# A change to a kernel

A Trainium2 kernel in Tile. Each change is traced through the code before it is run; then its result is given, and at the end why.

## The inputs

From the reference program:

~~~python
kernel_name = 'mk_conv_preact_d4_conv_nhwc192_1dd14b'
~~~

The reference program's inputs, by name, type and shape:

~~~text
x: float32 [8, 56, 56, 192]
L0_conv_p_w: float32 [576, 192]
L0_conv_p_b: float32 [576]
L0_conv_q_w: float32 [576, 192]
L0_conv_q_b: float32 [576]
L0_conv_v_w: float32 [576, 192]
L0_conv_v_b: float32 [576]
L0_conv_o_w: float32 [192, 576]
L0_conv_o_b: float32 [192]
L0_conv_slope: float32 [1, 576]
L0_conv_t1_w0: float32 [32, 1]
L0_conv_t1_b0: float32 [32]
L0_conv_t1_ws: float32 [3, 32, 32]
L0_conv_t1_bs: float32 [3, 32]
L0_conv_t1_wo: float32 [576, 32]
L0_conv_t1_bo: float32 [576]
L0_conv_t2_w0: float32 [32, 1]
L0_conv_t2_b0: float32 [32]
L0_conv_t2_ws: float32 [3, 32, 32]
L0_conv_t2_bs: float32 [3, 32]
L0_conv_t2_wo: float32 [576, 32]
L0_conv_t2_bo: float32 [576]
L1_conv_gamma: float32 [192]
L1_conv_beta: float32 [192]
L1_conv_w_qkv: float32 [192, 576]
L1_conv_b_qkv: float32 [576]
L1_conv_rel_table: float32 [169, 6]
L1_conv_w_proj: float32 [192, 192]
L1_conv_b_proj: float32 [192]
L1_conv_mask_matrix: float32 [64, 49, 49]
L2_conv_W_in: float32 [192, 384]
L2_conv_b_in: float32 [384]
L2_conv_conv_w: float32 [384, 1, 3, 3]
L2_conv_ln_g: float32 [384]
L2_conv_ln_b: float32 [384]
L2_conv_W_out: float32 [384, 192]
L2_conv_b_out: float32 [192]
L3_conv_dw_kernel: float32 [7, 7, 1, 192]
L3_conv_dw_bias: float32 [192]
L3_conv_ln_gamma: float32 [192]
L3_conv_ln_beta: float32 [192]
L3_conv_w0: float32 [192, 768]
L3_conv_b0: float32 [768]
L3_conv_w1: float32 [768, 192]
L3_conv_b1: float32 [192]
L3_conv_gamma: float32 [192]
~~~

## The kernel

This version passes the check below. Parts that the changes do not touch are left out, as marked.

~~~python
from contextlib import ExitStack
import numpy as np
import concourse.bass as bass
import concourse.tile as tile
from concourse import mybir
from concourse.masks import make_identity
from concourse._compat import with_exitstack
F32 = mybir.dt.float32
AF = mybir.ActivationFunctionType
ALU = mybir.AluOpType
AX = mybir.AxisListType
PSUM = bass.MemoryType.PSUM
DRAM = bass.MemoryType.DRAM
B, H, W, C = 8, 56, 56, 192
NT = H * W
HC = 96
TT = 392
NTT = NT // TT
# ... lines 19 to 24 stand in the diff
NPAIR = H // 2
NB = NPAIR + 3
ZP = 2 * W + 1
WS = 64
OP = 2 * WS
BAND = 4 * OP
BL = BAND + 56
CG = 16
NH = NT // 2
# ... lines 34 to 40 stand in the diff
    ("g3", 3), ("be3", 3), ("b0", 6), ("b1", 3), ("ls", 3),
]
VOFF = {}
NV = 0
for _n, _k in _VECS:
    VOFF[_n] = NV
    NV += _k
def _reversed(ap):
    dims = [list(d) for d in ap.ap]
    step, num = dims[-1]
    return bass.AP(ap.tensor, ap.offset + (num - 1) * step, dims[:-1] + [[-step, num]])
@with_exitstack
def kernel_body(ctx: ExitStack, tc: tile.TileContext, a: dict, out: bass.AP):
# ... lines 54 to 83 stand in the diff
    ident = const.tile([128, 128], F32, name="ident")
    make_identity(nc, ident)
    ones = const.tile([128, 128], F32, name="ones")
    nc.gpsimd.memset(ones, 1.0)
    mean192 = const.tile([HC, HC], F32, name="mean192")
    nc.gpsimd.memset(mean192, 1.0 / C)
    mean384 = const.tile([128, 128], F32, name="mean384")
    nc.gpsimd.memset(mean384, 1.0 / C2)
    eps5 = const.tile([128, 1], F32, name="eps5")
# ... lines 93 to 106 stand in the diff
    ones_d = dram.tile([1, nimg * CG * NB], F32, name="ones_d")
    xd = [dram.tile([C, NT], F32, name=f"xd{b}") for b in range(nimg)]
    def gn_stats(x, pool, psum):
        st = pool.tile([HC, 2, NTT, 6], F32, name="gn_st")
        mv = pool.tile([HC, 2, 2], F32, name="gn_mv")
        for k in range(2):
            for t in range(NTT):
                nc.vector.bn_stats(st[:, k, t, :], x[:, k, bass.ts(t, TT)])
            nc.vector.bn_aggr(mv[:, k, :], st[:, k].rearrange("p t s -> p (t s)"))
        gm = psum.tile([HC, 2], F32, name="gn_ps", tag="gn_ps", bufs=1)
        nc.tensor.matmul(gm, gmat, mv[:, :, 0], start=True, stop=True)
        mean = pool.tile([HC, 2], F32, name="gn_mean")
        nc.vector.tensor_copy(mean, gm)
        d = pool.tile([HC, 2], F32, name="gn_d")
        nc.vector.tensor_tensor(d, mv[:, :, 0], mean, ALU.subtract)
        nc.vector.tensor_tensor(d, d, d, ALU.mult)
        nc.vector.tensor_tensor(d, d, mv[:, :, 1], ALU.add)
        gv = psum.tile([HC, 2], F32, name="gn_ps2", tag="gn_ps", bufs=1)
        nc.tensor.matmul(gv, gmat, d, start=True, stop=True)
        sc = pool.tile([HC, 2], F32, name="gn_sc")
        nc.scalar.activation(sc, gv, AF.Sqrt, bias=eps5[0:HC])
        nc.vector.reciprocal(sc, sc)
# ... lines 129 to 134 stand in the diff
            g, j = divmod(t, 2)
            xs = X[:, :, bass.ts(t, TT)]
            mp = psum.tile([P, TT], F32, name="ln_mean", tag="ln_b", bufs=2)
            for k in range(NC):
                nc.tensor.matmul(mp, mean_w, X[:, k, bass.ts(t, TT)], start=(k == 0), stop=(k == NC - 1))
            nc.vector.tensor_tensor(xs, xs, mp.unsqueeze(1).to_broadcast([P, NC, TT]), ALU.subtract)
            sq = pool.tile([P, NC, TT], F32, name="ln_sq", bufs=2)
            nc.scalar.activation(sq, xs, AF.Square)
            for k in range(NC):
                nc.tensor.matmul(
                    vps[32 * g:32 * g + 32, j, 0:TT], mean_w[:, 0:32], sq[:, k, :],
                    start=(k == 0), stop=(k == NC - 1),
                )
        rs = pool.tile([128, 2, TT], F32, name="ln_rs", bufs=1)
        nc.scalar.activation(rs, vps[:, :, 0:TT], AF.Sqrt, bias=eps)
        nc.vector.reciprocal(rs, rs)
        for t in range(NTT):
            g, j = divmod(t, 2)
            xs = X[:, :, bass.ts(t, TT)]
            bp = psum.tile([P, TT], F32, name="ln_rstd", tag="ln_b", bufs=2)
            nc.tensor.matmul(
# ... lines 156 to 164 stand in the diff
            nc.sync.dma_start(wsT, a["wsT"])
            woT = pool.tile([32, 2, D1], F32, name="woT", bufs=1)
            nc.sync.dma_start(woT, a["woT"])
            so = VOFF["slope"]
            pw = pool.tile([128, 5, 56], F32, name="pw", bufs=1)
            nc.vector.memset(pw[:, :, 0:1], 1.0)
            sl = pw[:, :, 1]
            nc.vector.tensor_scalar(sl, vecs[:, so:so + 5], 0.0, 1.0, ALU.max, ALU.min)
            nc.vector.tensor_scalar(sl, sl, 1.0 - 0.95, 0.95, ALU.mult, ALU.add)
            k = 1
            while k < 55:
                n = min(k, 55 - k)
                nc.vector.tensor_tensor(
                    pw[:, :, k + 1:k + 1 + n], pw[:, :, 1:1 + n],
                    pw[:, :, k:k + 1].to_broadcast([128, 5, n]), ALU.mult,
                )
                k += n
            dec = pool.tile([128, 5, 111], F32, name="dec", bufs=1)
            nc.vector.tensor_copy(dec[:, :, 55:111], pw)
            nc.vector.tensor_copy(_reversed(dec[:, :, 0:55]), pw[:, :, 1:56])
            for i in range(2):
                m = f"m{i + 1}_"
                h = pool.tile([32, 111], F32, name="h")
# ... lines 188 to 194 stand in the diff
                nc.vector.tensor_scalar_max(h, h, 0.0)
# ... lines 196 to 202 stand in the diff
                    )
                    nc.sync.dma_start(coef[i, d0:d0 + M, :], co[0:M, c, :])
                for s in range(NSUB):
# ... lines 206 to 217 stand in the diff
            tab = a["rel"]
            for i in range(7):
                for h in range(HEADS):
                    nc.gpsimd.dma_start(
                        raw[7 * i:7 * i + 7, h].rearrange("p (i j) -> p i j", i=7),
                        bass.AP(tab.tensor, tab.offset + 13 * i + 169 * h, [[1, 7], [13, 7], [1, 7]]),
# ... lines 224 to 230 stand in the diff
            mask = a["mask"].rearrange("(g q r) n m -> g r n q m", q=4, r=2)
            for g in range(8):
                mk = pool.tile([128, 4, WN], F32, name="mk")
                nc.gpsimd.memset(mk, 0.0)
                for r in range(2):
                    nc.gpsimd.dma_start(mk[64 * r:64 * r + WN], mask[g, r])
                bm = pool.tile([128, 3, 4, 2, WN], F32, name="bmt")
                for h in range(HEADS):
                    nc.vector.tensor_tensor(
# ... lines 240 to 329 stand in the diff
            xn = big.tile([HC, 2, NT], F32, tag="big", name=f"xn1_{b}")
            with tc.tile_pool(name=f"l1a_{b}", bufs=2, space=PSUM) as psum:
                sc, sh = gn_stats(x, pool, psum)
                for k in range(2):
                    nc.vector.tensor_scalar(xn[:, k], x[:, k], sc[:, k:k + 1], sh[:, k:k + 1], ALU.mult, ALU.add)
                center_and_scale(xn, HC, 2, mean192, eps5[:, 0:1], pool, psum)
            psum = st.enter_context(tc.tile_pool(name=f"l1p_{b}", bufs=2, space=PSUM))
            S = psum.tile([128, 3, 512], F32, name="S", bufs=1)
            nc.vector.memset(S, 0.0)
            xv = xn.rearrange("p k (h w) -> p k h w", w=W)
            xo = x.rearrange("p k (h w) -> p k h w", w=W)
            def rolled(g):
                rows = [(0, 7, 7 * g + 3)] if g < 7 else [(0, 4, 52), (4, 7, 0)]
                for r0, r1, s0 in rows:
                    yield slice(r0, r1), slice(s0, s0 + r1 - r0), slice(0, 53), slice(3, 56)
                    yield slice(r0, r1), slice(s0, s0 + r1 - r0), slice(53, 56), slice(0, 3)
            for g in range(8):
                bm = pool.tile([128, 3, 8 * WN], F32, name="bm")
                nc.sync.dma_start(bm.rearrange("p a b -> p (a b)"), bmask[g])
                xr = pool.tile([HC, 2, 8, 7, 7], F32, name="xr")
                for k in range(2):
                    for dr, sr, dcol, scol in rolled(g):
# ... lines 352 to 359 left out
                        for dst, src in parts:
# ... lines 361 to 366 left out
                for m in range(2):
                    for which, dst in ((0, q), (1, kk)):
                        ps = psum.tile([HC, TT], F32, name="mm", tag="mm")
# ... lines 370 to 378 left out
                for w2 in range(4):
                    ps = psum.tile([WN, 2, C], F32, name="mmv", tag="mm")
# ... lines 381 to 388 left out
                for w in range(8):
                    cs = slice(WN * w, WN * w + WN)
# ... lines 391 to 410 left out
                for i in range(6):
                    tp = psum.tile([WN, 4, 128], F32, name="et_ps", tag="et")
# ... lines 413 to 432 left out
                for k in range(2):
                    ps = psum.tile([HC, 7, W], F32, name="pr", tag="mm")
# ... lines 435 to 440 left out
                    for dr, sr, dcol, scol in rolled(g):
                        xs = xo[:, k, sr, scol]
# ... lines 443 to 445 left out
    def layer2(x, b):
        with ExitStack() as st:
            pool = st.enter_context(tc.tile_pool(name=f"l2_{b}", bufs=1))
            psum = st.enter_context(tc.tile_pool(name=f"l2p_{b}", bufs=2, space=PSUM))
            sc, sh = gn_stats(x, pool, psum)
            xn = big.tile([HC, 2, NT], F32, tag="big", name=f"xn2_{b}")
# ... lines 452 to 458 left out
            for m in range(3):
# ... lines 460 to 464 left out
                for t in range(NTT):
                    ps = psum.tile([128, 7, W], F32, name="pin", tag="pj")
# ... lines 467 to 500 left out
            with tc.tile_pool(name=f"l2n_{b}", bufs=1) as lp:
                center_and_scale(mixed, 128, 3, mean384, eps5[:, 0:1], lp, psum)
            for t in range(NTT):
# ... lines 504 to 506 left out
                for k in range(2):
                    ps = psum.tile([HC, TT], F32, name="po2", tag="pj")
# ... lines 509 to 513 left out
                    xs = x[:, k, bass.ts(t, TT)]
                    nc.vector.scalar_tensor_tensor(xs, ps, vec("b_out", k, HC), xs, ALU.add, ALU.add)
    def layer3_in(x, b):
        with ExitStack() as st:
            pool = st.enter_context(tc.tile_pool(name=f"l3_{b}", bufs=2))
            psum = st.enter_context(tc.tile_pool(name=f"l3p_{b}", bufs=2, space=PSUM))
            nc.sync.dma_start(xd[b].rearrange("(k p) n -> p k n", p=HC), x)
            sc, sh = gn_stats(x, pool, psum)
            zp = pool.tile([HC, 2, NT + 2 * W], F32, name="zp", bufs=1)
            nc.gpsimd.memset(zp[:, :, 0:W], 0.0)
            nc.gpsimd.memset(zp[:, :, W + NT:], 0.0)
            for k in range(2):
                nc.vector.tensor_scalar(
                    zp[:, k, W:W + NT], x[:, k], sc[:, k:k + 1], sh[:, k:k + 1], ALU.mult, ALU.add
                )
            zt = pool.tile([2 * W, C, NB], F32, name="zt")
            nc.gpsimd.memset(zt[:, :, 0:1], 0.0)
            nc.gpsimd.memset(zt[:, :, NB - 1:NB], 0.0)
            for g, b0 in enumerate(range(0, NPAIR + 1, 4)):
                n = min(4, NPAIR + 1 - b0)
                tp = psum.tile([2 * W, 2, 512], F32, name="zps")
                for i in range(n):
                    for k in range(2):
                        t0 = 2 * W * (b0 + i)
                        nc.tensor.transpose(
                            tp[:, i // 2, C * (i % 2) + HC * k:C * (i % 2) + HC * (k + 1)],
                            zp[:, k, t0:t0 + 2 * W], ident[0:HC, 0:HC],
                        )
                if n == 4:
                    src = tp[:, :, 0:2 * C].rearrange("p j (i c) -> p c j i", i=2)
                    dst = zt[:, :, 1 + b0:5 + b0].rearrange("p c (j i) -> p c j i", i=2)
                else:
                    src, dst = tp[:, 0, 0:C], zt[:, :, 1 + b0]
                if g % 2 == 0:
                    nc.vector.tensor_copy(dst, src)
                else:
                    nc.scalar.copy(dst, src)
            nc.sync.dma_start(zd[b], zt)
    def convolve():
        band, row = a["band"], a["band_b"]
        with ExitStack() as st:
            pool = st.enter_context(tc.tile_pool(name="cv", bufs=2))
            psum = st.enter_context(tc.tile_pool(name="cvp", bufs=3, space=PSUM))
            for g in range(C // CG):
                cs = slice(g * CG, g * CG + CG)
                wt = pool.tile([ZP, CG, BAND], F32, name="wt")
                for r in range(2):
                    nc.sync.dma_start(
                        wt[r * W:(r + 1) * W],
                        bass.AP(band.tensor, band.offset + (2 * g * CG + r) * BL, [[1, W], [2 * BL, CG], [1, BAND]]),
                    )
                nc.sync.dma_start(wt[2 * W:ZP].rearrange("p c n -> p (c n)"), row[g:g + 1])
                zc = pool.tile([ZP, nimg, CG, NB], F32, name="zc")
                for b in range(nimg):
                    nc.sync.dma_start(zc[0:2 * W, b], zd[b][:, cs])
                nc.sync.dma_start(zc[2 * W:ZP].rearrange("p b c n -> p (b c n)"), ones_d)
                yc = pool.tile([OP, nimg, CG, NPAIR], F32, name="yc")
                for c4 in range(0, CG, 4):
                    ps = psum.tile([OP, 2, 512], F32, name="cps")
                    for i in range(4):
                        dst = ps[:, i // 2, 256 * (i % 2):256 * (i % 2) + nimg * NPAIR]
                        for q in range(4):
                            nc.tensor.matmul(
                                dst.rearrange("p (b n) -> p b n", n=NPAIR),
# ... lines 578 to 580 left out
                    for j in range(2):
                        src = ps[:, j].rearrange("p (i z) -> p i z", i=2)[:, :, 0:nimg * NPAIR]
                        src = src.rearrange("p i (b n) -> p b i n", n=NPAIR)
                        dst = yc[:, :, c4 + 2 * j:c4 + 2 * j + 2]
                        if j == 0:
                            nc.vector.tensor_copy(dst, src)
                        else:
                            nc.scalar.copy(dst, src)
                for b in range(nimg):
                    nc.sync.dma_start(yd[b][:, cs], yc[:, b])
# ... lines 591 to 601 stand in the diff
        mean = pool.tile([OP, NPAIR], F32, name="mean3")
        nc.vector.tensor_tensor(mean, st[:, :, 1], st[:, :, 4], ALU.add)
        d = pool.tile([OP, NPAIR], F32, name="d3")
        nc.vector.tensor_tensor(d, st[:, :, 1], st[:, :, 4], ALU.subtract)
        nc.vector.tensor_tensor(d, d, d, ALU.mult)
        var = pool.tile([OP, NPAIR], F32, name="var3")
        nc.vector.tensor_tensor(var, st[:, :, 2], st[:, :, 5], ALU.add)
        nc.vector.tensor_scalar(var, var, 1.0 / C, None, ALU.mult)
        nc.vector.scalar_tensor_tensor(var, d, 0.25, var, ALU.mult, ALU.add)
        rs = pool.tile([OP, NPAIR], F32, name="rs3")
        nc.scalar.activation(rs, var, AF.Sqrt, bias=eps6[0:OP])
        nc.vector.reciprocal(rs, rs)
        mr = pool.tile([OP, NPAIR], F32, name="mr3")
        nc.vector.scalar_tensor_tensor(mr, mean, -0.5, rs, ALU.mult, ALU.mult)
        y = pool.tile([128, 3, NH], F32, name="y3")
        for i0 in range(0, PH, 4):
            ni = min(4, PH - i0)
            yt = pool.tile([OP, 4, 3, 2, 64], F32, name="yt3")
            for i in range(ni):
                for s in range(2):
                    n = PH * s + i0 + i
                    nc.vector.tensor_scalar(
                        yt[:, i, :, s], yl[:, :, n].rearrange("p (j c) -> p j c", j=3),
                        rs[:, n:n + 1], mr[:, n:n + 1], ALU.mult, ALU.add,
                    )
            for j in range(3):
                tp = psum.tile([128, 4, OP], F32, name="tp3")
                for i in range(ni):
                    nc.tensor.transpose(
                        tp[:, i], yt[:, i, j].rearrange("p s c -> p (s c)"), ident[0:OP, 0:OP]
                    )
                src = tp[:, 0:ni].rearrange("p i (s w) -> p i s w", s=2)
                dims = [list(z) for z in src.ap]
                src = bass.AP(
                    src.tensor, src.offset + OP - 1,
                    [dims[0], dims[1], [-dims[2][0], 2], [-dims[3][0], W]],
                )
                dst = y[:, j, 2 * W * i0:2 * W * (i0 + ni)].rearrange("p (i s w) -> p i s w", s=2, w=W)
                nc.scalar.activation(dst, src, AF.Identity, bias=vec("be3", j), scale=vec("g3", j))
        for t in range(NTH):
            ts = bass.ts(t, TT)
            hid = pool.tile([128, 6, 2, TT], F32, name="hid")
            for m in range(6):
                ps = psum.tile([128, 2, 512], F32, name="ph")
                for j in range(3):
                    for s in range(2):
                        nc.tensor.matmul(
                            ps[:, s, 0:TT], w0[64 * s:64 * s + 64, j, m * 128:(m + 1) * 128],
                            y[64 * s:64 * s + 64, j, ts], start=(j == 0), stop=(j == 2),
                        )
                nc.scalar.activation(hid[:, m], ps[:, :, 0:TT], AF.Gelu, bias=vec("b0", m))
            for j in range(3):
                ps = psum.tile([128, TT], F32, name="po3")
                for m in range(6):
                    for s in range(2):
                        nc.tensor.matmul(
                            ps[64 * s:64 * s + 64], w1[:, m, 64 * j:64 * j + 64], hid[:, m, s],
                            start=(m == 0), stop=(m == 5),
                        )
                z = pool.tile([128, TT], F32, name="z3")
                nc.scalar.activation(z, ps, AF.Identity, bias=lsb[:, j:j + 1], scale=vec("ls", j))
                xs = x[:, j, ts]
                nc.vector.tensor_tensor(xs, xs, z, ALU.add)
            for s in range(2):
                o0 = s * NH + t * TT
# ... lines 667 to 689 stand in the diff
    f = {k: np.asarray(v) for k, v in inp.items()}
    def cols(v, p, n):
        o = np.zeros((128, n), np.float32)
        v = np.concatenate([v, np.zeros(p * n - v.size, np.float32)])
        o[:p] = v.reshape(n, p).T
        return o
    def both(v):
        return np.tile(v.reshape(3, 64).T, (2, 1))
    l0 = lambda n: f["L0_conv_" + n]
    l1 = lambda n: f["L1_conv_" + n]
# ... lines 700 to 708 stand in the diff
        "b_in": cols(l2("b_in"), 128, 3),
        "cw": l2("conv_w").reshape(3, 128, 9).transpose(1, 0, 2).reshape(128, 27),
        "g2": cols(l2("ln_g"), 128, 3), "be2": cols(l2("ln_b"), 128, 3), "b_out": cols(l2("b_out"), HC, 2),
        "g3": both(l3("ln_gamma")), "be3": both(l3("ln_beta")),
        "b0": cols(l3("b0"), 128, 6), "b1": both(l3("b1")), "ls": both(l3("gamma")),
    }
    for i in (1, 2):
        v[f"m{i}_w0"] = cols(l0(f"t{i}_w0").reshape(-1), 32, 1)
        v[f"m{i}_b0"] = cols(l0(f"t{i}_b0"), 32, 1)
        v[f"m{i}_bs"] = cols(l0(f"t{i}_bs").reshape(-1), 32, 3)
    band = np.zeros((C, 2, BL), np.float32)
    for r in range(2):
        for n in range(8):
            i = 2 * (n // 2) + r - n % 2
            if 0 <= i < 7:
                at = BAND - 1 - WS * n
                band[:, r, at - 3:at + 4] = l3("dw_kernel")[i, :, 0, :].T
    band_b = np.zeros((C, BAND), np.float32)
    band_b[:, 3 * OP:] = l3("dw_bias")[:, None]
    lag = 55 - np.arange(111)
# ... lines 729 to 734 stand in the diff
        "vecs": np.concatenate([v[n] for n, _ in _VECS], axis=1),
# ... lines 736 to 749 stand in the diff
    from concourse.bass_utils import run_bass_kernel_spmd as _run
    nc = _bacc.Bacc("TRN2", target_bir_lowering=False, num_devices=1)
    laid = _lay_out(inputs)
    arrays, args = {}, {}
    for name, v in laid.items():
        arrays[f"in_{name}_dram"] = v
        args[name] = nc.dram_tensor(f"in_{name}_dram", v.shape, F32, kind="ExternalInput").ap()
    out = nc.dram_tensor("out_0_dram", (B, C, NT), F32, kind="ExternalOutput").ap()
# ... lines 758 to 760 left out
    got = np.asarray(r.results[0]["out_0_dram"])
    return np.ascontiguousarray(got.transpose(0, 2, 1)).reshape(B, H, W, C)
~~~

## The check

Each version is built for the chip and then run in the instruction-level simulator with its race detector on. The run must end, and the outputs must be finite and agree with the reference within bounds. A version can fail by a data race, a semaphore race, a deadlock, NaN or inf, wrong values, a read of memory that it has not written, or a refusal by the build. The simulator fills memory that was never written with NaN and refuses most reads of bytes that still belong to an earlier tile. Tile gives a tile its slot at its first write; tiles of one tag take their slots in the order in which the code first writes them, while other ready work may be reordered; a deadlock over slots is found when the kernel is built.

## Change 1, to the kernel above

~~~diff
--- before.py
+++ after.py
@@ -19,6 +19,9 @@
 D1 = 576
 DCH = [(0, 128), (128, 128), (256, 128), (384, 128), (512, 64)]
 NSUB = D1 // 64
+PASSES = [((0, 1), (0, 1, 2, 3)), ((2, 3), (4, 5, 6, 7)), ((4,), (8,))]
+DPERM = [128 * c + 32 * (s % 4) + i for cs, ss in PASSES[:2] for s in ss for c in cs for i in range(32)]
+DPERM += range(512, D1)
 HEADS, HD, WN = 6, 32, 49
 C2 = 384
 EXP = 768
@@ -34,7 +37,7 @@
 NTH = NH // TT
 PH = NPAIR // 2
 _VECS = [
-    ("p_b", 5), ("q_b", 5), ("v_b", 5), ("slope", 5), ("bo1", 5), ("bo2", 5), ("o_b", 2),
+    ("p_b", 5), ("slope", 5), ("bo1", 5), ("bo2", 5), ("o_b", 3),
     ("m1_w0", 1), ("m1_b0", 1), ("m1_bs", 3), ("m2_w0", 1), ("m2_b0", 1), ("m2_bs", 3),
     ("g1", 2), ("be1", 2), ("bq", 2), ("bk", 2), ("bpr", 2),
     ("b_in", 3), ("cw", 27), ("g2", 3), ("be2", 3), ("b_out", 2),
@@ -54,30 +57,25 @@
     nc = tc.nc
     nimg = a["x"].shape[0]
     const = ctx.enter_context(tc.tile_pool(name="const", bufs=1))
-    front = ctx.enter_context(ExitStack())
-    early = front.enter_context(tc.tile_pool(name="early", bufs=1))
-    big = front.enter_context(tc.tile_pool(name="big", bufs=2))
     dram = ctx.enter_context(tc.tile_pool(name="dram", bufs=1, space=DRAM))
     def load_image(b):
         t = big.tile([HC, 2, NT], F32, tag="big", name=f"x_{b}")
         for k in range(2):
-            nc.sync.dma_start(t[:, k, :], a["x"][b, k * HC:(k + 1) * HC, :])
+            nc.sync.dma_start(t[:, k, :], x1[b][k * HC:(k + 1) * HC, :])
         return t
-    def resident(name, eng=nc.sync, pool=early):
-        t = pool.tile(list(a[name].shape), F32, name=name + "_sb")
+    def load_halves(pool, src, name):
+        t = pool.tile([128, 3, NH], F32, name=name)
+        for s in range(2):
+            nc.sync.dma_start(
+                t[64 * s:64 * s + 64], src.rearrange("(j p) n -> p j n", p=64)[:, :, s * NH:(s + 1) * NH]
+            )
+        return t
+    def resident(name, eng=nc.sync, pool=const):
+        t = pool.tile(list(a[name].shape), F32, name=name + "_sb", bufs=1)
         eng.dma_start(t, a[name])
         return t
-    x_next = load_image(0)
-    vecs = resident("vecs", pool=const)
-    gmat = resident("gmat")
-    w_pqv = resident("w_pqv")
-    w_o = resident("w_o", nc.gpsimd)
-    w_qkv = resident("w_qkv", nc.gpsimd)
-    w_proj = resident("w_proj", nc.gpsimd)
-    w_in = resident("w_in", nc.gpsimd)
-    w_out = resident("w_out", nc.gpsimd)
-    w0 = resident("w0", nc.gpsimd, const)
-    w1 = resident("w1", nc.gpsimd, const)
+    vecs = resident("vecs")
+    gmath = resident("gmath")
     def vec(name, i=0, rows=128):
         o = VOFF[name] + i
         return vecs[0:rows, o:o + 1]
@@ -93,14 +91,14 @@
     nc.gpsimd.memset(eps5, 1e-5)
     eps6 = const.tile([128, 1], F32, name="eps6")
     nc.gpsimd.memset(eps6, 1e-6)
-    vbias = const.tile([WN, 2, C], F32, name="vbias")
-    for r in range(2):
-        nc.gpsimd.dma_start(vbias[:, r, :], a["b_v"].partition_broadcast(WN))
     lsb = const.tile([128, 3], F32, name="lsb")
     nc.vector.tensor_tensor(
         lsb, vecs[:, VOFF["b1"]:VOFF["b1"] + 3], vecs[:, VOFF["ls"]:VOFF["ls"] + 3], ALU.mult
     )
-    toep = [dram.tile([NSUB, 64, 64, W], F32, name=f"toep{i}") for i in range(2)]
+    toep = [dram.tile([NSUB, 64, W, 64], F32, name=f"toep{i}") for i in range(2)]
+    qvw = [dram.tile([NSUB, W, H, 64], F32, name=f"qvw{b}") for b in range(nimg)]
+    qvh = [dram.tile([NT, D1], F32, name=f"qvh{b}") for b in range(nimg)]
+    x1 = [dram.tile([C, NT], F32, name=f"x1_{b}") for b in range(nimg)]
     bmask = dram.tile([8, 128, 3 * 4 * 2 * WN], F32, name="bmask")
     zd = [dram.tile([2 * W, C, NB], F32, name=f"zd{b}") for b in range(nimg)]
     yd = [dram.tile([OP, C, NPAIR], F32, name=f"yd{b}") for b in range(nimg)]
@@ -129,6 +127,29 @@
         sh = pool.tile([HC, 2], F32, name="gn_sh")
         nc.vector.scalar_tensor_tensor(sh, mean, -1.0, sc, ALU.mult, ALU.mult)
         return sc, sh
+    def gn_stats_halves(x, pool, psum, sc, sh):
+        st = pool.tile([128, 3, NTH, 6], F32, name="gh_st")
+        mv = pool.tile([128, 3, 2], F32, name="gh_mv")
+        for j in range(3):
+            for t in range(NTH):
+                nc.vector.bn_stats(st[:, j, t, :], x[:, j, bass.ts(t, TT)])
+            nc.vector.bn_aggr(mv[:, j, :], st[:, j].rearrange("p t s -> p (t s)"))
+        def over_groups(v, name):
+            ps = psum.tile([128, 3], F32, name=name, tag="gn_ps", bufs=2)
+            for j in range(3):
+                ks = [k for k in range(3) if abs(j - k) < 2]
+                for k in ks:
+                    nc.tensor.matmul(ps[:, j:j + 1], gmath[:, k, j, :], v[:, k:k + 1], start=(k == ks[0]), stop=(k == ks[-1]))
+            return ps
+        mean = pool.tile([128, 3], F32, name="gh_mean")
+        nc.vector.tensor_copy(mean, over_groups(mv[:, :, 0], "gh_m"))
+        d = pool.tile([128, 3], F32, name="gh_d")
+        nc.vector.tensor_tensor(d, mv[:, :, 0], mean, ALU.subtract)
+        nc.vector.tensor_tensor(d, d, d, ALU.mult)
+        nc.vector.tensor_tensor(d, d, mv[:, :, 1], ALU.add)
+        nc.scalar.activation(sc, over_groups(d, "gh_v"), AF.Sqrt, bias=eps5)
+        nc.vector.reciprocal(sc, sc)
+        nc.vector.scalar_tensor_tensor(sh, mean, -1.0, sc, ALU.mult, ALU.mult)
     def center_and_scale(X, P, NC, mean_w, eps, pool, psum):
         vps = psum.tile([128, 2, 512], F32, name="ln_var", tag="ln_var", bufs=1)
         for t in range(NTT):
@@ -156,9 +177,9 @@
                 bp, ones[32 * g:32 * g + 1, 0:P], rs[32 * g:32 * g + 1, j, :], start=True, stop=True
             )
             nc.vector.tensor_tensor(xs, xs, bp.unsqueeze(1).to_broadcast([P, NC, TT]), ALU.mult)
-    def build_toeplitz():
+    def build_toeplitz(psum):
         coef = dram.tile([2, D1, 112], F32, name="coef")
-        with tc.tile_pool(name="tz", bufs=2) as pool, tc.tile_pool(name="tz_ps", bufs=2, space=PSUM) as psum:
+        with tc.tile_pool(name="tz", bufs=2) as pool:
             pos = pool.tile([32, 111], F32, name="pos", bufs=1)
             nc.sync.dma_start(pos, a["pos"])
             wsT = pool.tile([32, 2, 3, 32], F32, name="wsT", bufs=1)
@@ -188,7 +209,7 @@
                 nc.vector.tensor_scalar(h, pos, vec(m + "w0", 0, 32), vec(m + "b0", 0, 32), ALU.mult, ALU.add)
                 for l in range(3):
                     nc.vector.tensor_scalar_max(h, h, 0.0)
-                    ps = psum.tile([32, 111], F32, name="hps")
+                    ps = psum.tile([32, 111], F32, name="hps", tag="gn_ps", bufs=2)
                     nc.tensor.matmul(ps, wsT[:, i, l, :], h, start=True, stop=True)
                     h = pool.tile([32, 111], F32, name="h")
                     nc.vector.tensor_scalar(h, ps, vec(m + "bs", l, 32), None, ALU.add)
@@ -196,7 +217,7 @@
                 co = pool.tile([128, 5, 112], F32, name="co")
                 nc.gpsimd.memset(co, 0.0)
                 for c, (d0, M) in enumerate(DCH):
-                    ps = psum.tile([128, 111], F32, name="aps")
+                    ps = psum.tile([128, 111], F32, name="aps", tag="gn_ps", bufs=2)
                     nc.tensor.matmul(ps[0:M], woT[:, i, d0:d0 + M], h, start=True, stop=True)
                     nc.vector.scalar_tensor_tensor(
                         co[0:M, c, 0:111], ps[0:M], vec(f"bo{i + 1}", c, M), dec[0:M, c, :], ALU.add, ALU.mult
@@ -206,12 +227,16 @@
                     hk = pool.tile([W, 64, W], F32, name="hk")
                     src = coef[i, s * 64:(s + 1) * 64, :]
                     nc.sync.dma_start(hk, bass.AP(src.tensor, src.offset, [[1, W], [112, 64], [1, W]]))
-                    tz = pool.tile([64, 64, W], F32, name="tzt")
+                    tz = pool.tile([64, W, 64], F32, name="tzt")
                     nc.gpsimd.memset(tz[32:64], 0.0)
-                    nc.vector.tensor_copy(_reversed(tz[0:W]), hk)
-                    nc.sync.dma_start(toep[i][s], tz)
-    def build_bias_mask():
-        with tc.tile_pool(name="bm", bufs=2) as pool, tc.tile_pool(name="bm_ps", bufs=1, space=PSUM) as psum:
+                    nc.vector.tensor_copy(_reversed(tz[0:W].rearrange("p w d -> p d w")), hk)
+                    if i == 0:
+                        nc.sync.dma_start(toep[i][s], tz)
+                    else:
+                        nc.sync.dma_start(toep[i][s, 8:64], tz[0:W])
+                        nc.sync.dma_start(toep[i][s, 0:8], tz[W:64])
+    def build_bias_mask(psum):
+        with tc.tile_pool(name="bm", bufs=2) as pool:
             rev = pool.tile([WN, WN], F32, name="rev", bufs=1)
             nc.gpsimd.dma_start(rev, a["rev49"])
             raw = pool.tile([WN, HEADS, WN], F32, name="raw", bufs=1)
@@ -224,7 +249,7 @@
                     )
             bt = pool.tile([128, HEADS, WN], F32, name="bt", bufs=1)
             nc.vector.memset(bt, 0.0)
-            bp = psum.tile([WN, HEADS * WN], F32, name="bp")
+            bp = psum.tile([WN, HEADS * WN], F32, name="bp", tag="gn_ps", bufs=2)
             nc.tensor.matmul(bp, rev, raw.rearrange("p h m -> p (h m)"), start=True, stop=True)
             for r in range(2):
                 nc.vector.tensor_copy(bt[64 * r:64 * r + WN].rearrange("p h m -> p (h m)"), bp)
@@ -240,90 +265,112 @@
                         bm[:, h % 3, :, h // 3, :], mk, bt[:, h:h + 1, :].to_broadcast([128, 4, WN]), ALU.add
                     )
                 nc.gpsimd.dma_start(bmask[g], bm.rearrange("p a b c d -> p (a b c d)"))
-    def layer0(x, b):
-        with ExitStack() as st:
-            pool = st.enter_context(tc.tile_pool(name=f"l0_{b}", bufs=2))
-            psum = st.enter_context(tc.tile_pool(name=f"l0p_{b}", bufs=2, space=PSUM))
-            sc, sh = gn_stats(x, pool, psum)
-            xn = big.tile([HC, 2, NT], F32, tag="big", name=f"xn0_{b}")
-            for k in range(2):
-                nc.vector.tensor_scalar(xn[:, k], x[:, k], sc[:, k:k + 1], sh[:, k:k + 1], ALU.mult, ALU.add)
-            def project(which, d0, M, t):
-                ps = psum.tile([128, TT], F32, name="pj", tag="pj")
-                for k in range(2):
-                    nc.tensor.matmul(
-                        ps[0:M], w_pqv[:, k, which, d0:d0 + M], xn[:, k, bass.ts(t, TT)],
-                        start=(k == 0), stop=(k == 1),
+    def layer0_qv(b, pool, psum, w_qv, b_qv):
+        x = load_halves(pool, a["x"][b], "x0")
+        sc, sh = scsh[:, b, 0], scsh[:, b, 1]
+        gn_stats_halves(x, pool, psum, sc, sh)
+        xn = pool.tile([128, 3, NH], F32, name="xn0")
+        for j in range(3):
+            nc.vector.tensor_scalar(xn[:, j], x[:, j], sc[:, j:j + 1], sh[:, j:j + 1], ALU.mult, ALU.add)
+        for i in range(PH):
+            qv = pool.tile([2 * W, 2, D1], F32, name="qv", bufs=3)
+            for n in range(2):
+                ns = slice(n * D1 // 2, (n + 1) * D1 // 2)
+                ps = [psum.tile([2 * W, 2, 512], F32, name=f"qv{s}", tag="qv") for s in range(2)]
+                for which in range(2):
+                    for j in range(3):
+                        for s in range(2):
+                            nc.tensor.matmul(
+                                ps[s][:, which, 0:D1 // 2], xn[64 * s:64 * s + 64, j, bass.ts(i, 2 * W)],
+                                w_qv[64 * s:64 * s + 64, j, which, ns], start=(j == 0), stop=(j == 2),
+                            )
+                for s in range(2):
+                    act = pool.tile([2 * W, 2, D1 // 2], F32, name="act", bufs=4)
+                    nc.vector.tensor_tensor(act, ps[s][:, :, 0:D1 // 2], b_qv[:, :, ns], ALU.add)
+                    nc.scalar.activation(act, act, AF.Silu)
+                    nc.vector.tensor_tensor(qv[:, s, ns], act[:, 0], act[:, 1], ALU.mult)
+            for s in range(2):
+                h0 = H // 2 * s + 2 * i
+                nc.sync.dma_start(qvh[b][h0 * W:(h0 + 2) * W], qv[:, s])
+                for r in range(2):
+                    nc.sync.dma_start(
+                        qvw[b][:, :, h0 + r].rearrange("s w d -> w s d"),
+                        qv[r * W:(r + 1) * W, s].rearrange("w (s d) -> w s d", d=64),
                     )
-                return ps[0:M]
-            for c, (d0, M) in enumerate(DCH):
-                qv = pool.tile([128, H, 64], F32, name="qv", bufs=1)
-                nc.gpsimd.memset(qv[:, :, W:64], 0.0)
-                for t in range(NTT):
-                    qs = pool.tile([128, TT], F32, name="qs")
-                    nc.scalar.activation(qs[0:M], project(1, d0, M, t), AF.Silu, bias=vec("q_b", c, M))
-                    vs = pool.tile([128, TT], F32, name="vs")
-                    nc.scalar.activation(vs[0:M], project(2, d0, M, t), AF.Silu, bias=vec("v_b", c, M))
-                    r3 = lambda z: z[0:M].rearrange("p (h w) -> p h w", w=W)
-                    nc.vector.tensor_tensor(qv[0:M, 7 * t:7 * t + 7, 0:W], r3(qs), r3(vs), ALU.mult)
-                o = pool.tile([W, 128, H], F32, name="o", bufs=1)
-                for u in range(M // 64):
-                    s = d0 // 64 + u
-                    q0 = 64 * u
-                    lt = pool.tile([128, 64, W], F32, name="lt")
-                    rt = pool.tile([128, 64, H], F32, name="rt")
-                    nc.sync.dma_start(lt[0:64], toep[0][s])
-                    nc.sync.dma_start(rt[64:64 + H], toep[1][s, 0:H])
-                    for grp in range(4):
-                        tp = psum.tile([128, 7, 64], F32, name="tpw", tag="tp")
+    def layer0_mix(b, pool, psum, ops, w_p, w_o):
+        x = load_halves(pool, a["x"][b], "x0")
+        xn = pool.tile([128, 3, NH], F32, name="xn0", bufs=1)
+        for j in range(3):
+            nc.vector.tensor_scalar(
+                xn[:, j], x[:, j], scsh[:, b, 0, j:j + 1], scsh[:, b, 1, j:j + 1], ALU.mult, ALU.add
+            )
+        for g, (chunks, subs) in enumerate(PASSES):
+            nu = len(chunks)
+            nd = 64 // nu
+            rows = 64 * (nu - 1) + W
+            o = pool.tile([120, H, 128], F32, name="o", bufs=1)
+            for t, s in enumerate(subs):
+                lt = pool.tile([120, W, 64], F32, name="lt")
+                rt = pool.tile([120, H, 64], F32, name="rt")
+                nc.sync.dma_start(lt[0:64], toep[0][s])
+                nc.sync.dma_start(lt[64:120], qvh[b].rearrange("(h w) d -> h w d", w=W)[:, :, 64 * s:64 * s + 64])
+                nc.sync.dma_start(rt[0:W], qvw[b][s])
+                nc.sync.dma_start(rt[W:120], toep[1][s])
+                for d0 in range(0, nd, 8):
+                    op = ops[d0 // 8 % 2]
+                    for i in range(8):
+                        for u in range(nu):
+                            d = nd * u + d0 + i
+                            nc.tensor.matmul(
+                                op[64 * u:64 * u + W, i, :], lt[0:120, :, d], rt[0:120, :, d], start=True, stop=True
+                            )
+                    dst = o[0:rows, :, nd * t + d0:nd * t + d0 + 8]
+                    src = op[0:rows].rearrange("p d h -> p h d")
+                    if (d0 // 8) % 2 == 0:
+                        nc.vector.tensor_copy(dst, src)
+                    else:
+                        nc.scalar.copy(dst, src)
+            for t in range(NTH):
+                ts = bass.ts(t, TT)
+                gated = []
+                for u, c in enumerate(chunks):
+                    d0, M = DCH[c]
+                    ps = psum.tile([128, 2, 512], F32, name="pj", bufs=1)
+                    for j in range(3):
+                        for s in range(2):
+                            nc.tensor.matmul(
+                                ps[0:M, s, 0:TT], w_p[64 * s:64 * s + 64, j, d0:d0 + M],
+                                xn[64 * s:64 * s + 64, j, ts], start=(j == 0), stop=(j == 2),
+                            )
+                    pp = pool.tile([128, 2, TT], F32, name=f"pp{u}")
+                    nc.scalar.activation(pp[0:M], ps[0:M, :, 0:TT], AF.Silu, bias=vec("p_b", c, M))
+                    ot = psum.tile([128, 2, 512], F32, name="ot", bufs=1)
+                    for s in range(2):
                         for i in range(7):
-                            p2 = 2 * (7 * grp + i)
-                            src = qv[q0:q0 + 64, p2:p2 + 2, :].rearrange("p a b -> p (a b)")
-                            nc.tensor.transpose(tp[:, i, :], src, ident[q0:q0 + 64, q0:q0 + 64])
-                        for par in range(2):
-                            dst = rt[0:64, :, 14 * grp + par:14 * grp + 14:2]
-                            src = tp[64 * par:64 * par + 64].rearrange("p i d -> p d i")
-                            if par == 0:
-                                nc.vector.tensor_copy(dst, src)
-                            else:
-                                nc.scalar.copy(dst, src)
-                    for grp in range(7):
-                        tp = psum.tile([H, 8, 64], F32, name="tph", tag="tp")
-                        for i in range(8):
+                            h = H // 2 * s + 7 * t + i
+                            u0 = 64 * u
                             nc.tensor.transpose(
-                                tp[:, i, :], qv[q0:q0 + 64, :, 8 * grp + i], ident[q0:q0 + 64, q0:q0 + 64]
+                                ot[0:M, s, i * W:(i + 1) * W], o[u0:u0 + W, h, 0:M], ident[u0:u0 + W, u0:u0 + W]
                             )
-                        dst = lt[64:64 + H, :, 8 * grp:8 * grp + 8]
-                        src = tp.rearrange("p i d -> p d i")
-                        if grp % 2 == 0:
-                            nc.vector.tensor_copy(dst, src)
-                        else:
-                            nc.scalar.copy(dst, src)
-                    for g8 in range(8):
-                        op = psum.tile([W, 8, H], F32, name="op", tag="op", bufs=1)
-                        for i in range(8):
-                            d = 8 * g8 + i
-                            nc.tensor.matmul(op[:, i, :], lt[0:120, d, :], rt[0:120, d, :], start=True, stop=True)
-                        dst = o[:, q0 + 8 * g8:q0 + 8 * g8 + 8, :]
-                        if g8 % 2 == 0:
-                            nc.vector.tensor_copy(dst, op)
-                        else:
-                            nc.scalar.copy(dst, op)
-                for t in range(NTT):
-                    pp = pool.tile([128, TT], F32, name="pp")
-                    nc.scalar.activation(pp[0:M], project(0, d0, M, t), AF.Silu, bias=vec("p_b", c, M))
-                    ot = psum.tile([128, 7, W], F32, name="ot", tag="ot", bufs=1)
-                    for i in range(7):
-                        nc.tensor.transpose(ot[0:M, i, :], o[:, 0:M, 7 * t + i], ident[0:W, 0:W])
-                    nc.vector.tensor_tensor(pp[0:M], pp[0:M], ot[0:M].rearrange("p a b -> p (a b)"), ALU.mult)
-                    for k in range(2):
-                        y = psum.tile([HC, TT], F32, name="y", tag="pj")
-                        nc.tensor.matmul(y, w_o[0:M, c, k * HC:(k + 1) * HC], pp[0:M], start=True, stop=True)
-                        xs = x[:, k, bass.ts(t, TT)]
-                        if c == 0:
-                            nc.vector.scalar_tensor_tensor(xs, y, vec("o_b", k, HC), xs, ALU.add, ALU.add)
-                        else:
-                            nc.vector.tensor_tensor(xs, xs, y, ALU.add)
+                    nc.vector.tensor_tensor(pp[0:M], pp[0:M], ot[0:M, :, 0:TT], ALU.mult)
+                    gated.append((c, M, pp))
+                for j in range(3):
+                    y = psum.tile([128, TT], F32, name="y")
+                    for c, M, pp in gated:
+                        for s in range(2):
+                            nc.tensor.matmul(
+                                y[64 * s:64 * s + 64], w_o[0:M, c, 64 * j:64 * j + 64], pp[0:M, s],
+                                start=(c == gated[0][0]), stop=(c == gated[-1][0]),
+                            )
+                    xs = x[:, j, ts]
+                    if g == 0:
+                        nc.vector.scalar_tensor_tensor(xs, y, vec("o_b", j), xs, ALU.add, ALU.add)
+                    else:
+                        nc.vector.tensor_tensor(xs, xs, y, ALU.add)
+        for s in range(2):
+            nc.sync.dma_start(
+                x1[b].rearrange("(j p) n -> p j n", p=64)[:, :, s * NH:(s + 1) * NH], x[64 * s:64 * s + 64]
+            )
     def layer1(x, b):
         with ExitStack() as st:
             pool = st.enter_context(tc.tile_pool(name=f"l1_{b}", bufs=2))
@@ -591,11 +638,7 @@
     def layer3_out(b, pool, psum):
         yl = pool.tile([OP, C, NPAIR], F32, name="yl")
         nc.sync.dma_start(yl, yd[b])
-        x = pool.tile([128, 3, NH], F32, name="x3")
-        for s in range(2):
-            nc.sync.dma_start(
-                x[64 * s:64 * s + 64], xd[b].rearrange("(j p) n -> p j n", p=64)[:, :, s * NH:(s + 1) * NH]
-            )
+        x = load_halves(pool, xd[b], "x3")
         st = pool.tile([OP, NPAIR, 6], F32, name="st3")
         for n in range(NPAIR):
             nc.vector.bn_stats(st[:, n], yl[:, :, n])
@@ -667,23 +710,52 @@
                 nc.sync.dma_start(
                     out[b].rearrange("(j p) n -> p j n", p=64)[:, :, o0:o0 + TT], x[64 * s:64 * s + 64, :, ts]
                 )
-    build_toeplitz()
-    build_bias_mask()
-    with tc.tile_pool(name="one", bufs=1) as pool:
-        one = pool.tile([1, nimg * CG * NB], F32, name="one")
+    scsh = const.tile([128, nimg, 2, 3], F32, name="scsh")
+    with ExitStack() as st:
+        pool = st.enter_context(tc.tile_pool(name="qv", bufs=2))
+        psum = st.enter_context(tc.tile_pool(name="qvp", bufs=3, space=PSUM))
+        w_qv = resident("w_qv", nc.scalar, pool)
+        b_qv = pool.tile([2 * W, 2, D1], F32, name="b_qv", bufs=1)
+        nc.scalar.dma_start(b_qv.rearrange("p a d -> p (a d)"), a["b_qv"].partition_broadcast(2 * W))
+        layer0_qv(0, pool, psum, w_qv, b_qv)
+        build_toeplitz(psum)
+        build_bias_mask(psum)
+        one = pool.tile([1, nimg * CG * NB], F32, name="one", bufs=1)
         nc.gpsimd.memset(one, 1.0)
         nc.gpsimd.dma_start(ones_d, one)
-    for b in range(nimg):
-        x = x_next
-        layer0(x, b)
-        layer1(x, b)
-        layer2(x, b)
-        if b + 1 < nimg:
-            x_next = load_image(b + 1)
-        layer3_in(x, b)
-    front.close()
+        for b in range(1, nimg):
+            layer0_qv(b, pool, psum, w_qv, b_qv)
+    with ExitStack() as st:
+        pool = st.enter_context(tc.tile_pool(name="mix", bufs=2))
+        psum = st.enter_context(tc.tile_pool(name="mixp", bufs=2, space=PSUM))
+        w_p = resident("w_p", nc.gpsimd, pool)
+        w_o = resident("w_o", nc.gpsimd, pool)
+        ops = [psum.tile([128, 8, H], F32, name=f"op{k}", bufs=1) for k in range(2)]
+        for op in ops:
+            nc.vector.memset(op, 0.0)
+        for b in range(nimg):
+            layer0_mix(b, pool, psum, ops, w_p, w_o)
+    with ExitStack() as st:
+        early = st.enter_context(tc.tile_pool(name="early", bufs=1))
+        big = st.enter_context(tc.tile_pool(name="big", bufs=2))
+        gmat, w_qkv, w_proj, w_in, w_out = (
+            resident(n, nc.gpsimd, early) for n in ("gmat", "w_qkv", "w_proj", "w_in", "w_out")
+        )
+        vbias = early.tile([WN, 2, C], F32, name="vbias")
+        for r in range(2):
+            nc.gpsimd.dma_start(vbias[:, r, :], a["b_v"].partition_broadcast(WN))
+        x_next = load_image(0)
+        for b in range(nimg):
+            x = x_next
+            layer1(x, b)
+            layer2(x, b)
+            if b + 1 < nimg:
+                x_next = load_image(b + 1)
+            layer3_in(x, b)
     convolve()
     with tc.tile_pool(name="l3o", bufs=2) as pool, tc.tile_pool(name="l3op", bufs=2, space=PSUM) as psum:
+        w0 = resident("w0", nc.gpsimd, pool)
+        w1 = resident("w1", nc.gpsimd, pool)
         for b in range(nimg):
             layer3_out(b, pool, psum)
 def _lay_out(inp):
@@ -700,9 +772,8 @@
     l2 = lambda n: f["L2_conv_" + n]
     l3 = lambda n: f["L3_conv_" + n]
     v = {
-        "p_b": cols(l0("p_b"), 128, 5), "q_b": cols(l0("q_b"), 128, 5), "v_b": cols(l0("v_b"), 128, 5),
-        "slope": cols(l0("slope").reshape(-1), 128, 5),
-        "bo1": cols(l0("t1_bo"), 128, 5), "bo2": cols(l0("t2_bo"), 128, 5), "o_b": cols(l0("o_b"), HC, 2),
+        "p_b": cols(l0("p_b"), 128, 5), "slope": cols(l0("slope").reshape(-1)[DPERM], 128, 5),
+        "bo1": cols(l0("t1_bo")[DPERM], 128, 5), "bo2": cols(l0("t2_bo")[DPERM], 128, 5), "o_b": both(l0("o_b")),
         "g1": cols(l1("gamma"), HC, 2), "be1": cols(l1("beta"), HC, 2),
         "bq": cols(l1("b_qkv")[0:C], HC, 2), "bk": cols(l1("b_qkv")[C:2 * C], HC, 2),
         "bpr": cols(l1("b_proj"), HC, 2),
@@ -729,6 +800,9 @@
     halves = lambda w: w.reshape(2, HC, -1).transpose(1, 0, 2)
     blocks = lambda w: w.reshape(-1, 128, w.shape[-1]).transpose(1, 0, 2)
     w_o = np.concatenate([l0("o_w").T, np.zeros((64, C), np.float32)])
+    twice = lambda w: np.tile(w.reshape((3, 64) + w.shape[1:]).swapaxes(0, 1), (2,) + (1,) * w.ndim)
+    group = np.arange(C) // 6
+    gmath = np.where(group[:, None] == group, 1.0 / 12.0, 0.0).reshape(3, 64, 3, 64).transpose(1, 0, 2, 3)
     return {k: np.ascontiguousarray(z) for k, z in {
         "band": band, "band_b": band_b.reshape(C // CG, -1),
         "x": f["x"].reshape(-1, NT, C).transpose(0, 2, 1),
@@ -736,14 +810,16 @@
         "gmat": np.kron(np.eye(16), np.full((6, 6), 1.0 / 6.0)).astype(np.float32),
         "pos": np.broadcast_to(np.where(lag >= 0, lag, -56 - lag), (32, 111)).astype(np.float32),
         "rev49": np.eye(WN, dtype=np.float32)[::-1],
-        "w_pqv": halves(np.stack([l0("p_w").T, l0("q_w").T, l0("v_w").T], axis=1)).reshape(HC, 2, 3, D1),
+        "gmath": np.tile(gmath, (2, 1, 1, 2)).astype(np.float32),
+        "w_p": twice(l0("p_w").T), "w_qv": twice(np.stack([l0("q_w").T[:, DPERM], l0("v_w").T[:, DPERM]], axis=1)),
+        "b_qv": np.concatenate([l0("q_b")[DPERM], l0("v_b")[DPERM]]),
         "w_o": blocks(w_o),
         "wsT": np.stack([l0("t1_ws"), l0("t2_ws")]).transpose(3, 0, 1, 2),
-        "woT": np.stack([l0("t1_wo").T, l0("t2_wo").T], axis=1),
+        "woT": np.stack([l0("t1_wo").T[:, DPERM], l0("t2_wo").T[:, DPERM]], axis=1),
         "w_qkv": halves(l1("w_qkv")), "w_proj": halves(l1("w_proj")), "b_v": l1("b_qkv")[2 * C:],
         "rel": l1("rel_table")[::-1].T, "mask": l1("mask_matrix"),
         "w_in": halves(l2("W_in")), "w_out": blocks(l2("W_out")),
-        "w0": np.tile(l3("w0").reshape(3, 64, EXP).transpose(1, 0, 2), (2, 1, 1)), "w1": blocks(l3("w1")),
+        "w0": twice(l3("w0")), "w1": blocks(l3("w1")),
     }.items()}
 def kernel(**inputs):
     import concourse.bacc as _bacc
~~~

### Trace

1. Hunks in order.
- `PASSES`, `DPERM`: chunk/sub-block grouping and a channel permutation.
- `_VECS`: drops `q_b`, `v_b`; `o_b` gets 3 columns; 99 columns in all.
- Head: `early`/`big` move; `load_image` reads `x1`; new `load_halves`; `gmath` resident.
- DRAM: `toep` becomes [9,64,56,64]; new `qvw`, `qvh`, `x1`.
- `gn_stats_halves`: PSUM tag `gn_ps`, bufs 2.
- `build_toeplitz`, `build_bias_mask`: `hps`, `aps`, `bp` join `gn_ps`; `tz` is [64,56,64]; `toep[1]` is written in two parts.
- `layer0` splits into `layer0_qv` and `layer0_mix`.
- `layer3_out` uses `load_halves`.
- Driver: pools `qv`/`qvp`, `mix`/`mixp`, `early`/`big`; `w0`, `w1` move to `l3o`.
- Host: permuted weights, `twice`, `gmath`, `b_qv`.

2. PSUM banks. `qvp`: tag `qv` is 2 banks × 3 = 6, and `gn_ps` is 1 × 2 (largest `bp`, 294×4 = 1176 B); total 8. `mixp`: `op0` 1, `op1` 1 (1792 B each), `pj` 2, `ot` 2, `y` 2; total 8. Both fit exactly.

3. SBUF at the peak (`const` + `qv` + `tz`), bytes per partition, rounded to 32, `nimg` = 8.
- `const`: 416 + 4608 + 512 + 512 + 384 + 512 + 3×32 + 192 = 7232.
- `qv`: `w_qv` 13824, `b_qv` 4608, `x0` 37632, `xn0` 37632, `gh_*` 576+64+64+64, `qv` 13824, `act` 9216, `one` 15872; sum 133376.
- `tz`: 448 + 768 + 4608 + 1120 + 2240 + `h` 896 + `co` 4480 + `hk` 28672 + `tzt` 28672 = 71904.
The total is 212512. The Trainium skill, "SBUF — State Buffer", gives about 208 KiB usable, which is 212992. It fits with 480 B to spare; the figure is approximate and the rounding is assumed. `mix` sums to 165760 plus `const`, far below.

4. Group statistics. Do groups cross chunks? Groups 60–65 and 126–131 span j=0/1 and j=1/2, and `abs(j - k) < 2` gives ks [0,1], [0,1,2], [1,2]. The weight 1/12 covers 6 channels × 2 halves, tiled over both partition halves. The three accumulation groups share a bank. The Trainium skill, "PSUM — Partial Sum Buffer", says a start clears bits and leaves data, and that matmuls complete in program order. Group j stops before j+1 starts, so column j survives.

5. `layer0_qv`. PH = 14 and 14×112 = 1568 = NH. For i=0, s=0, `h0` = 0; for i=13, s=1, `h0` = 54, rows 54 and 55. All 56 rows of `qvh` and `qvw` are written once. Each output is 288 fp32 in bank `which`, with j=0..2 accumulated before the next `which`. Row tiles s=0 and s=1 write different tiles, `ps[0]` and `ps[1]`. Can three slots deadlock? n=0 takes slots 0 and 1; n=1 takes slot 2 and the slot of the previous `ps[0]`. That slot is released by the `act` add, which needs only work written before it: no cycle. The add has one PSUM input, and `act[:, 0]`, `act[:, 1]` both start at partition 0.

6. Shared `gn_ps`. Code order is `gh_m`, `gh_v` (image 0), `hps`, `aps`, `bp`, then image 1's pair. Each is released by a reader written directly after it. `bp` needs the `bm` pool, which needs only `tz` work that precedes it. The chain runs forward only.

7. Toeplitz layout. `memset(tz[32:64], 0.0)` then the reversed copy into `tz[0:W]` leaves rows 56–63 zero. The reversed dim is w, step −64, as the old last dim was w. `toep[1][s, 0:8]` gets zeros and `[s, 8:64]` gets `tz[0:W]`. In the mix, `lt` rows 0–55 hold T0, 56–63 zero, 64–119 `qvh`[h,w,d]. `rt` rows 0–55 hold `qvw`[w,h,d]; `rt[W:120]` puts zeros at 56–63 and T1 at 64–119. All 120 rows of both are written, and `lt[0:120, :, d]`ᵀ·`rt[0:120, :, d]` is the old sum over w plus the sum over h.

8. Permutation. In sub-block s, position 32u+i is channel 128·c + 32·(s%4) + i. Pass 0, t=1, u=1, `d0`=8, i=0: d = 40, channel 128+32+8 = 168. It lands in `o[64:120, :, 40]`, column 40 of chunk 1, channel 168. Correct. Pass 2: nu=1, nd=64, rows=56, columns 0–63, M=64, identity order. `slope`, `bo1`, `bo2`, `woT`, `w_qv`, `b_qv` are permuted; `w_p`, `p_b`, `w_o` act on natural order and are not.

9. `op` reads. `op[0:rows]` with rows=120 includes partitions 56–63, which no matmul writes. `nc.vector.memset(op, 0.0)` writes them once, and starts leave data in place (step 4), so the read is of written zeros. Every `op` matmul has `start=True, stop=True`; the u=0 and u=1 outputs begin at partitions 0 and 64, column tiles of one bank. `ops` persist as tiles, so Tile orders each rewrite after the previous copy.

10. `o` reads. `o[u0:u0 + W, h, 0:M]` needs columns 0–127 in passes 0 and 1 (four t × 32) and 0–63 on partitions 0–55 in pass 2; steps 8 and 9 show those written in each new `o`. h = 28s+7t+i matches `xn[..., ts]`: t=3, s=1, i=6 gives 55.

11. Row tiles into one bank? The same PSUM page warns against it. `pj` sends row tile s to bank s. One `ot` tile uses one `u0` for all 14 transposes; the next `ot` takes the single slot only after the `pp` multiply has read it. `y` uses K=M from partition 0, and its two groups lie in quadrants 0–1 and 2–3, each with its own start. No two row tiles meet in a bank unordered.

12. New names. `scsh[:, b]` is written in `layer0_qv(b)` before `layer0_mix` reads it. `xn` is made from `x` before the residual updates, a tracked write after read. `o_b` is added at g=0 only, laid out by `both`. `x1[b]` is written for both halves before `load_image`. `big`, `gmat`, `vbias`, `w0`, `w1` are bound before the closures run. `twice` on [192,2,576] gives [128,3,2,576]; on `w0` it equals the old tiling. The bodies of layers 1 and 2 are partly left out; the names they use keep their shapes.

13. Weighing. No step finds a race, a cycle, an unwritten read or a wrong index. The residual risks are at build time: the 480 B margin of step 3, then the one-column fp32 matmuls of step 4, on which the Trainium skill does not say more. The riskiest new access is `op[0:rows]` over partitions 56–63, closed by `nc.vector.memset(op, 0.0)`. The version is expected to pass, with a refusal for space as the next most likely result.

Verdict before the run: it passes the check (chance of passing: 66 in 100).

### Result

The version passed the check. It also gave the right result on a Trainium2 chip.

## Why change 1 passed

A near version read memory that it had not written, or went out of bounds:

~~~text
RuntimeError: Attempt to read data for psum tensor op_6649 (id: 482) accessed memory that's potentially conflicting with
  - aps_1056 (line 220, id: 73)
  - gh_m_5881 (line 138, id: 424)
~~~

From that version to this one:

~~~diff
--- before.py
+++ after.py
@@ -298,5 +298,5 @@
                         qv[r * W:(r + 1) * W, s].rearrange("w (s d) -> w s d", d=64),
                     )
-    def layer0_mix(b, pool, psum, w_p, w_o):
+    def layer0_mix(b, pool, psum, ops, w_p, w_o):
         x = load_halves(pool, a["x"][b], "x0")
         xn = pool.tile([128, 3, NH], F32, name="xn0", bufs=1)
@@ -318,5 +318,5 @@
                 nc.sync.dma_start(rt[W:120], toep[1][s])
                 for d0 in range(0, nd, 8):
-                    op = psum.tile([128, 8, H], F32, name="op")
+                    op = ops[d0 // 8 % 2]
                     for i in range(8):
                         for u in range(nu):
@@ -731,6 +731,9 @@
         w_p = resident("w_p", nc.gpsimd, pool)
         w_o = resident("w_o", nc.gpsimd, pool)
+        ops = [psum.tile([128, 8, H], F32, name=f"op{k}", bufs=1) for k in range(2)]
+        for op in ops:
+            nc.vector.memset(op, 0.0)
         for b in range(nimg):
-            layer0_mix(b, pool, psum, w_p, w_o)
+            layer0_mix(b, pool, psum, ops, w_p, w_o)
     with ExitStack() as st:
         early = st.enter_context(tc.tile_pool(name="early", bufs=1))
~~~

The exposed place is `src = op[0:rows]` in `layer0_mix`. In passes 0 and 1, `rows` = 64 + 56 = 120, but the matmuls write only `op[64 * u:64 * u + W, i, :]`, partitions 0–55 and 64–119. No matmul writes partitions 56–63.

The rule comes from the check and the message: in most reads, this copy's included, every byte read must have been written under the tile being read. `nc.vector.memset(op, 0.0)` writes the gap once, and `op = ops[d0 // 8 % 2]` reuses the same two tiles, so the zeros stay theirs. The Trainium skill, "PSUM — Partial Sum Buffer", says a starting matmul clears written-bits and leaves unwritten bytes alone.

The near version took a fresh `psum.tile([128, 8, H], F32, name="op")` on each trip, with no memset. The read of `op_6649` met bytes still belonging to `aps_1056` and `gh_m_5881`, `gn_ps` tiles of the closed `qvp` pool. The message names no partitions; 56–63 is likely. The old `op` had `W` partitions, all written, so it had no gap.

Those rows only reach `o[56:64]`, which the transposes of `o[u0:u0 + W, h, 0:M]` skip, so the near version's results on a chip would likely be unharmed (not run).

The trace in hindsight. Step 9 decided it: it found partitions 56–63 of `op[0:rows]` and closed them with the memset on persistent tiles, likely the read that the near version failed on. The sums recount: 7232 + 133376 + 71904 = 212512, 480 B under 212992, and 165760 for `mix`. The result settles both open doubts of step 13: the pools fit, and the one-column fp32 matmuls build and gave the right result on the chip. Step 3 rested on assumed rounding and an approximate limit, step 6 on a guess about what the `bm` pool waits for, and step 12 on partly left-out bodies of layers 1 and 2.

To carry over. When matmul outputs are packed at partitions 0 and 64 with fewer than 64 rows each and one copy evacuates the whole span, check who writes the gap partitions under that tile's name. A single memset covers them only if the same tile is reused on every trip.
